# A change to a kernel

A Trainium2 kernel in raw Bass. Each change is traced through the code before it is run; then its result is given, and at the end why.

## The inputs

From the reference program:

~~~python
kernel_name = 'mk_seq_preln_d2_jaxref_r8_d9a99d'
~~~

The reference program's inputs, by name, type and shape:

~~~text
L0_attn_x: float32 [4, 1024, 128]
L0_attn_Wq: float32 [128, 128]
L0_attn_Wk: float32 [128, 128]
L0_attn_Wv: float32 [128, 128]
L0_attn_Wo: float32 [128, 128]
L0_ffn_Wq: float32 [128, 512]
L0_ffn_Wk: float32 [128, 512]
L0_ffn_Wv: float32 [128, 512]
L0_ffn_Wqa: float32 [128, 64]
L0_ffn_Wqb: float32 [64, 512]
L0_ffn_Wka: float32 [128, 64]
L0_ffn_Wkb: float32 [64, 512]
L0_ffn_Wg1a: float32 [128, 16]
L0_ffn_Wg1b: float32 [16, 512]
L0_ffn_bg1: float32 [512]
L0_ffn_Wg2a: float32 [128, 16]
L0_ffn_Wg2b: float32 [16, 512]
L0_ffn_bg2: float32 [512]
L0_ffn_We: float32 [128, 4]
L0_ffn_Wga: float32 [128, 64]
L0_ffn_Wgb: float32 [64, 512]
L0_ffn_norm_w: float32 [64]
L0_ffn_Wo: float32 [512, 128]
L1_attn_Wqkv_w: float32 [128, 384]
L1_attn_Wqkv_b: float32 [384]
L1_attn_out_w: float32 [128, 128]
L1_attn_out_b: float32 [128]
L1_attn_W_static: float32 [16, 8, 8]
L1_attn_Lambda_raw: float32 [16, 8, 8]
L1_attn_Gamma: float32 [16, 8, 8]
L1_attn_gate_w1: float32 [128, 64]
L1_attn_gate_b1: float32 [64]
L1_attn_gate_w2: float32 [64, 16]
L1_attn_gate_b2: float32 [16]
L1_ffn_Wg: float32 [16, 128]
L1_ffn_We_gate: float32 [16, 64, 128]
L1_ffn_We_up: float32 [16, 64, 128]
L1_ffn_We_down: float32 [16, 128, 64]
L1_ffn_Ws_gate: float32 [256, 128]
L1_ffn_Ws_up: float32 [256, 128]
L1_ffn_Ws_down: float32 [128, 256]
L1_ffn_Wsg: float32 [1, 128]
~~~

## The kernel

This version passes the check below. Parts that the changes do not touch are left out, as marked.

~~~python
from contextlib import ExitStack
import numpy as np
import concourse.bass as bass
from concourse import mybir
ALU = mybir.AluOpType
ACT = mybir.ActivationFunctionType
AX = mybir.AxisListType
F32 = mybir.dt.float32
BF16 = mybir.dt.bfloat16
P = 128
BANK = 512
EPS = 1e-5
HEADS, HD = 16, 8
GROUP = 4
GROUPS = HEADS // GROUP
WINDOW = 64
GLA_HEADS, GLA_D = 8, 64
PAIRS = GLA_HEADS // 2
GLA_CHUNK = 64
ROUTES = 4
# ... lines 21 to 25 left out
SPLIT = 3
# ... lines 27 to 29 left out
class Signal:
    def __init__(self, sem, known):
        self.sem, self.known, self.count, self.at = sem, known, 0, {}
    def up(self, event, by=1):
        self.count += by
        self.at[event] = self.count
        return self.sem
# ... lines 37 to 41 left out
    def wait_ge(self, signal, event):
        value = signal.value(event)
        if value > self.passed.get(signal, 0):
            self.passed[signal] = value
            self.e.wait_ge(signal.sem, value)
def constant_columns():
    r = np.arange(P)[:, None]
    c = np.arange(P)[None, :]
    mid = (r < GLA_CHUNK) * np.ones((1, 1))
# ... lines 51 to 86 left out
def build(nc, x_in, packed, x_out, place, batches, T, known):
    sizes = {k: a.shape[1] for k, a in packed.items()}
    NT = T // P
# ... lines 90 to 93 left out
    with ctx:
# ... lines 95 to 99 left out
        pe, dv, ac, gp, sp = (Queue(e) for e in (nc.tensor, nc.vector, nc.scalar, nc.gpsimd, nc.sync))
# ... lines 101 to 104 left out
        def carve(shape, dt=F32):
            n = int(np.prod(shape[1:]))
            words = n if dt == F32 else (n + 1) // 2
            ap = arena[0:shape[0], used[0]:used[0] + words]
            used[0] += words
            assert used[0] <= ARENA, used[0]
            if dt != F32:
                ap = ap.bitcast(dt)
            if len(shape) > 2:
                names = "abcdef"[:len(shape) - 1]
                ap = ap.rearrange(f"p ({' '.join(names)}) -> p {' '.join(names)}", **dict(zip(names, shape[1:])))
            return ap
        def w(name, a=0, b=None):
            layer, first, rows, cols = place[name]
# ... lines 119 to 133 left out
        scratch = {s: nc.dram_tensor(f"scratch_{s}", (batches, SPLIT, P, T), BF16, kind="Internal").ap() for s in "qk"}
        whole = {s: nc.dram_tensor(f"whole_{s}", (batches, P, T), F32, kind="Internal").ap() for s in "qk"}
        weights_in = {k: signal(f"weights_in_{k}") for k in "kastbcd"}
        x_in_done = [signal(f"x_in_{b}") for b in range(batches)]
        constants_made = signal("constants_made")
# ... lines 139 to 144 left out
        def sp_load_x(b):
            for n in range(0, NT, 4):
                tiles = slice(b * NT + n, b * NT + n + 4)
                nc.sync.dma_start(x[:, tiles, :], x_dram[:, tiles, :]).then_inc(x_in_done[b].up("all", 16), 16)
        def sp_load_constants_early(staged):
            nc.sync.dma_start(staged[:, 0:sizes["s"]], packed["s"]).then_inc(weights_in["s"].up("all", 16), 16)
        def sp_load_constants_late(staged):
            nc.sync.dma_start(staged[:, sizes["s"]:sizes["s"] + sizes["t"]], packed["t"]).then_inc(
                weights_in["t"].up("all", 16), 16)
        def act_constants_early(staged):
            ac.wait_ge(weights_in["k"], "all")
            for v, t in ident_bf.items():
                nc.scalar.activation(t[:, :], ident, ACT.Copy, scale=v).then_inc(constants_made.up(v), 1)
            ac.wait_ge(weights_in["s"], "all")
            for n in BF_EARLY:
                first = place[n][1]
                nc.scalar.activation(w3[n][:, :], staged[:, first:first + place[n][3]], ACT.Copy).then_inc(
                    constants_made.up("early"), 1)
        def act_constants_late(staged):
            ac.wait_ge(weights_in["t"], "all")
            for n in BF_LATE:
                first = sizes["s"] + place[n][1]
                nc.scalar.activation(w3[n][:, :], staged[:, first:first + place[n][3]], ACT.Copy).then_inc(
                    constants_made.up("all"), 1)
# ... lines 169 to 180 left out
        def dve_norm_stats(s, b):
            if s == "a":
                dv.wait_ge(x_in_done[b], "all")
# ... lines 184 to 200 left out
        def act_norm(s, b):
            nc.scalar.preload_act_table_set("natural_log_exp_and_others")
            ac.wait_ge(weights_in["k"], "all")
# ... lines 204 to 209 left out
        def dve_norm_tiles(s, b, h):
            dv.wait_ge(norm_step, (s, b, 3))
            for n in range(4 * h, 4 * h + 4):
                if len(xn_order) >= 4:
                    dv.wait_ge(xn_turned, xn_order[-4])
                xn_order.append((s, b, n))
                nc.vector.tensor_scalar(xn[n % 4][:, :], x[:, b * NT + n, :], moments[:, n, 0:1], rstd[:, 3, n:n + 1],
                                        ALU.subtract, ALU.mult).then_inc(xn_made.up((s, b, n)), 1)
        def pool_norm_tiles(s, b, h):
            gp.wait_ge(norm_step, (s, b, 3))
            for n in range(4 * h, 4 * h + 4):
                if len(xn_order) >= 4:
                    gp.wait_ge(xn_turned, xn_order[-4])
                xn_order.append((s, b, n))
                nc.gpsimd.tensor_scalar(xn[n % 4][:, :], x[:, b * NT + n, :], moments[:, n, 0:1], rstd[:, 3, n:n + 1],
                                        ALU.subtract, ALU.mult).then_inc(xn_made.up((s, b, n)), 1)
        def pe_norm_turn(s, b, h, ps):
            pe.wait_ge(weights_in["k"], "all")
# ... lines 228 to 235 left out
        PARTS = ((0, 0), (0, 1), (0, 2), (1, 0), (1, 1), (2, 0))
        PLACES = {"q": (((0, 3, 1),), ((3, 2, 1),), ((5, 1, 1),)), "k": (((0, 2, 3), (5, 1, 1)), ((1, 2, 3),), ((2, 1, 1),))}
        SCORE = len(PARTS) * HD
        SHIFT = SCORE + SPLIT
        EIGHT = HEADS // 2
        SIDES = EIGHT // 2
        TILE_PAIRS = NT // 2
        a_stacks = {s: [carve([P, HEADS // 2, T], BF16) for i in range(2)] for s in "qk"}
        a_parts = {s: carve([P, SPLIT, T], BF16) for s in "qk"}
# ... lines 245 to 247 left out
        a_neg = carve([P, NT, SPLIT * EIGHT], BF16)
        a_neg_rest = carve([P, NT, EIGHT])
        a_neg_T = [carve([SPLIT * EIGHT, T], BF16) for i in range(2)]
        a_probs = [carve([P, 2 * BANK]) for i in range(3)]
        o_T = carve([P, GROUPS, T])
        a_odd = carve([P, 2, T + WINDOW])
# ... lines 254 to 259 stand in the diff
                                                         signal("a_low_made"))
        a_scratch_there = {s: signal(f"a_scratch_there_{s}") for s in "qk"}
        a_stack_there = {(i, e): signal(f"a_stack_there_{i}{e}") for i in range(2) for e in range(2)}
        a_shift_there = [signal(f"a_shift_there_{i}") for i in range(2)]
        a_valued, a_values_made = signal("a_valued"), signal("a_values_made")
        a_row_scored, a_max_taken, a_neg_step = signal("a_row_scored"), signal("a_max_taken"), signal("a_neg_step")
        a_neg_turned, a_neg_T_made = signal("a_neg_turned"), signal("a_neg_T_made")
        a_key_scored, a_weights_made, a_weighed = signal("a_key_scored"), signal("a_weights_made"), signal("a_weighed")
        a_odd_copied = signal("a_odd_copied")
        a_summed, a_turned, a_att_step = signal("a_summed"), signal("a_turned"), signal("a_att_step")
        a_att_turned, a_attT_made, a_mixed, a_added = (signal("a_att_turned"), signal("a_attT_made"), signal("a_mixed"),
                                                       signal("a_added"))
        def window_order():
            units = [(b, e) for b in range(batches) for e in range(2)]
# ... lines 274 to 285 stand in the diff
                if u > 1:
# ... lines 287 to 311 stand in the diff
                    done += 1
# ... lines 313 to 327 stand in the diff
            for item in order:
                if item[0] in on_ring:
                    slot[item] = slots[len(slot) % len(slots)]
            unit = lambda b, e: 2 * b + e
            step_of = lambda b, e, m: unit(b, e) * NT + m
            step_at = lambda i: (i // NT // 2, i // NT % 2, i % NT)
            half = lambda r, rows: slice(64 * r, 64 * r + rows)
            pair_of = lambda e, i: SIDES * e + i
            both = lambda ap: ap.rearrange("p (r c) -> p r c", r=2)
            def pe_wait_free(item):
                kind, b = item[0], item[1]
                if kind == "turn":
# ... lines 340 to 346 left out
                elif kind == "S":
                    pe.wait_ge(a_neg_T_made, item[1:3])
                elif kind == "W":
                    pe.wait_ge(a_weights_made, item)
                elif kind == "V":
# ... lines 352 to 359 left out
            def pe_program():
                taken = []
                pe.wait_ge(weights_in[s], "all")
                pe.wait_ge(a_sums_cleared, "all")
                def masks(ps, names):
                    for c in range(2):
                        for r in range(2):
                            nc.tensor.matmul(ps[half(c, 64), r * BANK:(r + 1) * BANK].rearrange("p (i c) -> p i c", c=P),
                                             ident_bf[2.0 ** 60][half(r, 64), 64 * r:64 * r + 64],
                                             w3[names[c]][half(r, 64), :].unsqueeze(1).to_broadcast([64, SIDES, P]),
                                             start=True, stop=False, skip_group_check=True)
                for item in order:
                    kind = item[0]
                    ps = slot.get(item)
                    if ps is not None:
                        if len(taken) >= len(slots):
                            pe_wait_free(taken[-len(slots)])
                        taken.append(item)
                    if kind == "turn":
# ... lines 379 to 393 left out
                    elif kind == "M":
                        _, b, e, n = item
                        qs, ks = a_stacks["q"][b % 2], a_stacks["k"][b % 2]
                        pe.wait_ge(constants_made, "early")
                        pe.wait_ge(a_stack_there[b % 2, e], (b, e))
                        masks(ps, ("win_first" if n == 0 else "win_row", "win_row"))
                        for i in range(SIDES):
# ... lines 401 to 417 left out
                    elif kind == "W":
                        _, b, e, m = item
                        qs, ks = a_stacks["q"][b % 2], a_stacks["k"][b % 2]
                        pe.wait_ge(a_shift_there[unit(b, e) % 2], (b, e))
# ... lines 422 to 433 left out
                    elif kind == "V":
# ... lines 435 to 438 left out
                        for r in range(2):
                            for i in range(SIDES):
# ... lines 441 to 449 left out
                    elif kind == "att":
# ... lines 451 to 453 left out
                        for n in (2 * p, 2 * p + 1):
                            for g in range(GROUPS):
                                o = (n % 2) * BANK + g * P
                                mm = nc.tensor.transpose(ps[:, o:o + P], o_T[:, g, n * P:(n + 1) * P], ident)
# ... lines 458 to 471 left out
            def dve_program():
                for ps in slots:
                    nc.vector.memset(ps[:, :], 0.0).then_inc(a_sums_cleared.up("all"), 1)
                for item in order:
# ... lines 476 to 485 left out
                    elif kind in ("q", "k"):
                        b = item[1]
                        dv.wait_ge(a_split, (kind, b, "high"))
                        if b:
                            dv.wait_ge(a_low_made, (kind, b - 1))
                        nc.vector.tensor_tensor(a_rest[kind][:, :], ps[:, :], a_parts[kind][:, 0, :], ALU.subtract).then_inc(
# ... lines 492 to 499 left out
                            a_values_made.up((b, h)), 1)
                    elif kind == "M":
                        _, b, e, n = item
                        u = unit(b, e)
                        dv.wait_ge(a_row_scored, item)
                        if u >= 2:
# ... lines 506 to 517 stand in the diff
                        nc.vector.tensor_tensor(o_T[:, 2 * e:2 * e + 2, m * P:(m + 1) * P], even, a_odd[:, :, m * P:(m + 1) * P],
                                                ALU.add).then_inc(a_summed.up(u), 1)
                    elif kind == "att":
                        _, b, p = item
                        view = ps[:, :].rearrange("p (h c) -> p h c", c=32)
                        inv, at = a_inv[p % 2], a_att[p % 2]
                        dv.wait_ge(a_turned, (b, p))
# ... lines 525 to 530 left out
                        nc.vector.tensor_tensor(at[:, :].rearrange("p (h d) -> p h d", d=HD), view[:, :, 0:HD],
                                                inv[:, :].unsqueeze(2).to_broadcast([P, 2 * HEADS, HD]), ALU.mult).then_inc(
# ... lines 533 to 539 left out
            def act_program():
                for item in order:
# ... lines 542 to 545 left out
                    elif kind == "turn":
# ... lines 547 to 550 left out
                    elif kind in ("q", "k"):
                        b = item[1]
                        ac.wait_ge(a_projected, (kind, b))
                        if b:
                            ac.wait_ge(a_scratch_there[kind], b - 1)
                        nc.scalar.activation(a_parts[kind][:, 0, :], ps[:, :], ACT.Copy).then_inc(
                            a_split.up((kind, b, "high")), 1)
                    elif kind == "mid":
                        _, b, side = item
                        ac.wait_ge(a_rest_made, (side, b))
# ... lines 561 to 567 stand in the diff
                        ac.wait_ge(a_neg_turned, (b, e))
                        if u >= 2:
# ... lines 570 to 583 stand in the diff
                        if u >= 3:
                            ac.wait_ge(a_weighed, step_at(u - 3))
                        nc.scalar.activation(a_probs[u % 3][:, :], ps[:, :], ACT.Exp, scale=ATT_SCALE).then_inc(
                            a_weights_made.up(item), 1)
                    elif kind == "D":
                        _, b, e, m = item
                        u = step_of(b, e, m)
                        cols = min(P, T - m * P - WINDOW)
                        first = m * P + WINDOW
# ... lines 593 to 595 left out
                        nc.scalar.activation(a_odd[:, :, first:first + cols],
                                             both(slot["V", b, e, m][:, BANK:BANK + 2 * P])[:, :, 0:cols],
                                             ACT.Copy).then_inc(a_odd_copied.up(u), 1)
                    elif kind == "tp" and item[2] < TILE_PAIRS:
                        _, b, p = item
                        ac.wait_ge(a_att_turned, (b, p))
                        if p >= 2:
                            ac.wait_ge(a_mixed, (b, p - 2))
                        elif b:
                            ac.wait_ge(a_mixed, (b - 1, TILE_PAIRS - 2 + p))
                        nc.scalar.activation(a_attT[p % 2][:, :], ps[:, 0:2 * P], ACT.Copy).then_inc(a_attT_made.up((b, p)), 1)
# ... lines 607 to 643 stand in the diff
                    for first in (32, 96):
                        nc.gpsimd.memset(words(a_stacks["k"][i][first:first + 32, :, :]), TWO_ONES).then_inc(
                            a_cleared.up((("shift", i) if first == 96 else ("shift", i, first))), 1)
                        gp.wait_ge(a_cleared, ("shift", i) if first == 96 else ("shift", i, first))
                    nc.gpsimd.memset(a_values[i][:, :, :, HD:HD + 1], 1.0).then_inc(a_cleared.up(("ones", i)), 1)
                    gp.wait_ge(a_cleared, ("ones", i))
                    if i == 0:
                        nc.gpsimd.memset(a_odd[:, :, 0:WINDOW], 0.0).then_inc(a_cleared.up("first"), 1)
                        gp.wait_ge(a_cleared, "first")
                        for side in "qk":
                            pool_low(side, 0)
                            gp.wait_ge(a_low_made, (side, 0))
                for item in order:
# ... lines 657 to 659 left out
                    elif kind == "mid" and item[1]:
                        pool_low(item[2], item[1])
                    elif kind == "M" and item[3] == NT - 1:
                        _, b, e, n = item
                        u = unit(b, e)
                        part = lambda a: a_neg[:, :, :].rearrange("p n (r a i) -> p n r a i", r=2, a=SPLIT)[:, :, :, a, :]
# ... lines 666 to 678 left out
            def pool_low(side, b):
                gp.wait_ge(a_split, (side, b, "mid"))
                gp.wait_ge(a_rest_made, (side, b))
                if b:
                    gp.wait_ge(a_scratch_there[side], b - 1)
                nc.gpsimd.tensor_tensor(a_parts[side][:, 2, :], a_rest[side][:, :], a_parts[side][:, 1, :],
                                        ALU.subtract).then_inc(a_low_made.up((side, b)), 1)
# ... lines 686 to 691 left out
        PARTS = ((0, 0), (0, 1), (1, 0), (1, 1), (0, 2), (2, 0))
        SCORE = len(PARTS) * HD
        SHIFT = SCORE + SPLIT
# ... lines 695 to 698 left out
        c_parts = carve([P, SPLIT, T], BF16)
        c_values = [carve([P, NT, HEADS, HD + 1]) for i in range(2)]
        c_max = carve([P, NT, 2, HEADS])
        c_neg = carve([P, NT, SPLIT * GROUP], BF16)
        c_neg_rest = carve([P, NT, GROUP])
        c_neg_T = [carve([SPLIT * GROUP, T], BF16) for i in range(2)]
# ... lines 705 to 738 left out
        KEY_STEPS = [(c, j) for c in range(HALVES) for j in range((c + 1) * BANK // P)]
        def causal_order():
            units = [(b, g) for b in range(batches) for g in range(GROUPS)]
            maxima = lambda u: [("M", *u, n, k) for n in range(NT) for k in range(len(causal_pieces(n)))]
            loads = lambda b, side: [[("L", b, side, i)] for i in range(len(PARTS) // 2)]
# ... lines 744 to 754 left out
            ahead = []
            for u in range(1, len(units)):
                rows = maxima(units[u])
# ... lines 758 to 761 left out
            lead, taken, done = 14, 0, 0
            ratio = (len(maxima(units[0])) + 1) / (2 * len(KEY_STEPS))
            late = None
            side = [[] for u in units for k in KEY_STEPS]
            for b in range(batches):
                at = b * GROUPS * len(KEY_STEPS)
# ... lines 768 to 785 left out
            for b, g in units:
                for k, (c, j) in enumerate(KEY_STEPS):
# ... lines 788 to 797 left out
                    late = ("V", b, g, c, j)
# ... lines 799 to 801 left out
        def causal():
# ... lines 803 to 814 left out
            unit = lambda b, g: b * GROUPS + g
# ... lines 816 to 818 left out
            def pe_wait_free(item):
# ... lines 820 to 822 left out
                elif kind in ("q", "k"):
                    pe.wait_ge(c_split, (kind, b, "high"))
# ... lines 825 to 847 left out
            def pe_program():
                taken = []
                pe.wait_ge(weights_in[s], "all")
                pe.wait_ge(constants_made, "all")
                for item in order:
                    kind = item[0]
                    ps = slot.get(item)
                    if ps is not None:
                        if len(taken) >= 3:
                            pe_wait_free(taken[-3])
# ... lines 858 to 927 left out
                    elif kind == "W":
                        _, b, g, c, j, i = item
                        pe.wait_ge(c_shift_there[unit(b, g) % 2], (b, g))
# ... lines 931 to 946 left out
                    elif kind == "V":
# ... lines 948 to 952 left out
                        pe.wait_ge(c_sums_cleared, "all")
# ... lines 954 to 992 left out
            def dve_program():
                for i in range(2):
                    nc.vector.memset(acc[i][:, :], 0.0).then_inc(c_sums_cleared.up("all"), 1)
                dv.wait_ge(weights_in[s], "all")
# ... lines 997 to 1002 left out
                for item in order:
# ... lines 1004 to 1011 left out
                    elif kind in ("q", "k") and item[1] == 0:
                        dv.wait_ge(c_split, (kind, 0, "high"))
# ... lines 1014 to 1016 left out
                        dv.wait_ge(c_split, (kind, 0, "mid"))
# ... lines 1018 to 1020 left out
                    elif kind == "gate2":
# ... lines 1022 to 1026 left out
                        nc.vector.tensor_tensor(alpha[:, :, :], ps[:, 0:NT * HEADS].rearrange("p (n h) -> p n h", h=HEADS),
                                                w("c_gb2_row").unsqueeze(1).to_broadcast([P, NT, HEADS]), ALU.add).then_inc(
# ... lines 1029 to 1040 left out
                    elif kind == "v":
                        _, b, h = item
                        dv.wait_ge(c_valued, (b, h))
                        if b >= 2:
                            dv.wait_ge(c_weighed, ("V", b - 2, GROUPS - 1, *KEY_STEPS[-1]))
# ... lines 1046 to 1050 left out
                    elif kind == "M":
# ... lines 1052 to 1063 left out
                        if n == NT - 1 and k == len(causal_pieces(n)) - 1:
                            dv.wait_ge(c_max_taken, item)
                            late = c_max[:, NT // 2:NT, :, g * GROUP:(g + 1) * GROUP]
                            nc.vector.tensor_tensor(late[:, :, 0, :], late[:, :, 0, :], late[:, :, 1, :], ALU.min).then_inc(
# ... lines 1068 to 1074 left out
                    elif kind == "att":
                        _, b, p = item
                        view = ps[:, :].rearrange("p (n h c) -> p n h c", n=2, c=32)
                        share, at = c_share[p % 2], c_att[p % 2]
# ... lines 1079 to 1091 left out
                        nc.vector.tensor_tensor(
                            at[:, :, :].rearrange("p n (h d) -> p n h d", d=HD), view[:, :, :, 0:HD],
                            share[:, :, :].unsqueeze(3).to_broadcast([P, 2, HEADS, HD]), ALU.mult).then_inc(
# ... lines 1095 to 1102 left out
            def act_program():
                nc.scalar.preload_act_table_set("natural_log_exp_and_others")
                ac.wait_ge(weights_in[s], "all")
# ... lines 1106 to 1108 left out
                for item in order:
# ... lines 1110 to 1152 left out
                    elif kind == "beta":
                        b = item[1]
                        ac.wait_ge(c_gate_mm, (b, 3))
                        ac.wait_ge(c_gate_mm, (min(b + 1, batches - 1), 2))
                        nc.scalar.activation(c_beta_T[:, :], ps[:, :], ACT.Copy).then_inc(c_gate_act.up((b, "beta")), 1)
                    elif kind == "S":
# ... lines 1159 to 1163 left out
                        nc.scalar.activation(c_neg_T[u % 2][:, :], ps[0:SPLIT * GROUP, :], ACT.Copy).then_inc(
# ... lines 1165 to 1196 left out
            def sp_fetch(b, j):
                for side in "kq":
                    row = whole[side][b].rearrange("(r j p) t -> j r p t", r=2, j=HD)[j]
# ... lines 1200 to 1207 left out
            def sp_program():
                for item in order:
# ... lines 1210 to 1218 left out
                    elif kind == "L":
# ... lines 1220 to 1224 left out
                        for i in (2 * k, 2 * k + 1):
                            rows = scratch[side][b, PARTS[i]["qk".index(side)]].rearrange("(r d p) t -> r d (p t)", r=2, d=HD)
                            for r in range(2):
                                first = 64 * r + i * HD
# ... lines 1229 to 1231 left out
                    elif kind == "S":
# ... lines 1233 to 1235 left out
                        for r in range(2):
                            for p in range(2):
                                first = (2 * r + p) * SPLIT
# ... lines 1239 to 1372 left out
        def dve_first_largest(key, scores, eq, run, out, top, keep):
            n = scores.shape[2]
            flat = lambda ap: ap.rearrange("p a b -> p (a b)")
# ... lines 1376 to 1411 left out
        up, dn = two([P, BANK]), two([P, BANK])
# ... lines 1413 to 1445 left out
        def gla_order():
            norms = lambda b: [("norm", b), ("root", b), ("turn", b, 0), ("turn", b, 1)]
            gates = lambda b, h: [("gate", b, h, k) for k in range(PAIRS // 2)]
            ahead = lambda n: [("vk", n), ("sum", n, 0), ("mx", n), ("soft", n), ("routed", n), ("sum", n, 1), ("qk1", n),
# ... lines 1450 to 1469 left out
            for i in range(TILES):
# ... lines 1471 to 1475 left out
                for k, items in enumerate(beside(i // NT, i % NT)):
                    at = 4 + 6 * k
# ... lines 1478 to 1480 left out
        def gla():
# ... lines 1482 to 1540 left out
            def pe_program():
                taken = []
# ... lines 1543 to 1545 left out
                for item in order:
# ... lines 1547 to 1580 left out
                    elif kind == "z":
                        b, h = half_of(t)
                        pe.wait_ge(low_made, (b, h))
                        for i in range(2):
                            rows = slice(64 + 32 * i, 96 + 32 * i)
# ... lines 1586 to 1588 left out
                    elif kind == "mx":
                        hot, first, weight = (o[t // NT % 2][:, tok(t)] for o in (hot_T, hot1_T, w_T))
# ... lines 1591 to 1715 left out
            def dve_program():
                for item in order:
# ... lines 1718 to 1749 left out
                    elif kind == "mx":
# ... lines 1751 to 1755 left out
                        nc.vector.tensor_tensor(
                            mixed[:, P:P + 2 * ROUTES].rearrange("p (k r) -> p k r", k=2),
                            route_hot[t // NT % 2][:, t % NT, :].unsqueeze(1).to_broadcast([P, 2, ROUTES]),
                            w("half").unsqueeze(2).to_broadcast([P, 2, ROUTES]), ALU.mult).then_inc(
# ... lines 1760 to 1810 left out
                    elif kind == "sc":
# ... lines 1812 to 1818 left out
                        nc.vector.tensor_tensor(
                            masked[i][:, :].rearrange("p (h c) -> p h c", c=P), ps[:, :].rearrange("p (h c) -> p h c", c=P),
                            mask.unsqueeze(1).to_broadcast([P, GLA_HEADS, P]), ALU.mult).then_inc(gla_masked.up((t, i)), 1)
                    elif kind == "kv":
                        p0 = 2 * item[2]
                        src = ps[:, :].rearrange("p (a c) -> p a c", a=2)[:, :, 0:DENSE * GLA_D]
                        flat = lambda ap: ap[:, p0:p0 + 2, :, :].rearrange("p a r d -> p a (r d)")
                        dv.wait_ge(kv_mm, (t, item[2]))
                        if t % NT:
                            dv.wait_ge(state_decayed, t)
                            nc.vector.tensor_tensor(flat(state), src, flat(state_mid), ALU.add).then_inc(
                                state_step.up((t, "state", item[2])), 1)
                        else:
                            if t:
                                dv.wait_ge(state_decayed, t - 1)
                            nc.vector.tensor_copy(flat(state), src).then_inc(state_step.up((t, "state", item[2])), 1)
# ... lines 1835 to 1859 left out
            def act_program():
                for item in order:
# ... lines 1862 to 1871 left out
                    elif kind == "rows_hot":
                        rows = SPLIT * ROUTES
                        ac.wait_ge(gla_cleared, "all")
# ... lines 1875 to 1877 left out
                        nc.scalar.activation(hot_T[t % 2][0:rows, :], ps[0:rows, :], ACT.Copy).then_inc(
                            rows_made.up("first"), 1)
                        nc.scalar.activation(hot1_T[t % 2][0:rows, :], ps[0:rows, :], ACT.Copy,
                                             scale=w("route_first", 0, 1)[0:rows, :]).then_inc(rows_made.up((kind, t)), 1)
                    elif kind == "rows_w":
                        rows = SPLIT * ROUTES
                        ac.wait_ge(rows_turned, (kind, t))
                        nc.scalar.activation(w_T[t % 2][0:rows, :], ps[0:rows, :], ACT.Copy).then_inc(
                            rows_made.up((kind, t)), 1)
                    elif kind == "low":
                        _, b, h = item
                        ac.wait_ge(low_mm, (b, h))
                        ac.wait_ge(weights_in["b"], "all")
# ... lines 1891 to 1938 left out
                    elif kind == "sum":
# ... lines 1940 to 1948 left out
                        d, first = (1, 0) if i == 0 else (ROUTES, 1)
# ... lines 1950 to 1970 left out
            def pool_program():
                for t in (*w_T, *hot_T, *hot1_T):
                    nc.gpsimd.memset(t[:, :], 0.0).then_inc(gla_cleared.up("rows"), 1)
                nc.gpsimd.memset(keep4[:, :, :], 1.0).then_inc(gla_cleared.up("keep"), 1)
                gp.wait_ge(gla_cleared, "keep")
                nc.gpsimd.memset(keep4[:, :, 0:1], 0.0).then_inc(gla_cleared.up("all"), 1)
                for item in order:
# ... lines 1978 to 1982 left out
                    elif kind == "qk2" and t % NT:
# ... lines 1984 to 1987 left out
                        for r in range(ROUTES):
                            nc.gpsimd.tensor_tensor(
                                pair_cols(q2m[t % 2][:, r, :]), pair_cols(q2[t % 2][:, :]),
                                hot_b[:, r * P:(r + 1) * P].unsqueeze(1).to_broadcast([P, PAIRS, P]), ALU.mult).then_inc(
# ... lines 1992 to 2038 left out
        def moe():
# ... lines 2040 to 2048 left out
            items = list(index)
# ... lines 2050 to 2060 left out
            def pe_program():
                taken = []
                left = None
                pe.wait_ge(weights_in["d"], "all")
# ... lines 2065 to 2075 left out
                for item in order:
                    kind = item[0]
                    ps = slot.get(item)
                    if ps is not None:
                        if len(taken) >= 3:
                            pe_wait_free(taken[-3])
# ... lines 2082 to 2091 left out
                    elif kind == "rows":
                        b = item[1]
                        pe.wait_ge(route_step, ((s, b), "part", SPLIT - 1))
# ... lines 2095 to 2097 left out
                    elif kind == "hidden":
# ... lines 2099 to 2106 left out
                        pe.wait_ge(constants_made, "all")
                        if index[item]:
                            pe.wait_ge(hidden_step, (items[index[item] - 1], "weighed"))
# ... lines 2110 to 2117 left out
            def dve_first(b, ps):
# ... lines 2119 to 2130 left out
                dv.wait_ge(moe_cleared, "all")
# ... lines 2132 to 2158 left out
            def dve_program():
                for item in order:
# ... lines 2161 to 2168 left out
                    elif kind == "second":
                        dve_second(item[1])
                    elif kind == "hidden":
# ... lines 2172 to 2180 left out
                        if i >= 3:
                            dv.wait_ge(downed, items[i - 3])
                        nc.vector.tensor_tensor(hid[i % 3][:, :], a, spread[:, :], ALU.mult).then_inc(
                            hidden_step.up((item, "weighed")), 1)
                        if f == 0 and i:
                            dve_add(items[i - 1])
                    elif kind == "flush":
                        dve_add(items[-1])
# ... lines 2189 to 2194 left out
            def act_program():
                for item in order:
# ... lines 2197 to 2200 left out
                    elif kind == "turn":
# ... lines 2202 to 2205 left out
                    elif kind == "logits":
# ... lines 2207 to 2209 left out
                        if b:
                            ac.wait_ge(route_step, ((s, b - 1), "part", SPLIT - 1))
                        nc.scalar.activation(moe_w[:, :, EXPERTS], lg[:, :, EXPERTS], ACT.Exp, scale=-1.0).then_inc(
                            shared_gate.up(b), 1)
                    elif kind == "rows":
# ... lines 2215 to 2219 left out
                    elif kind == "hidden":
                        i = index[item]
                        ac.wait_ge(hidden_mm, (item, "gate"))
                        if i >= 2:
                            ac.wait_ge(hidden_step, (items[i - 2], "weighed"))
                        nc.scalar.activation(act[i % 2][:, :], ps[:, 0:BANK], ACT.Silu).then_inc(silu_made.up(item), 1)
            def pool_program():
                nc.gpsimd.memset(keep16[:, :, :], 1.0).then_inc(moe_cleared.up("ones"), 1)
                nc.gpsimd.memset(moe_rows[:, :, :], 0.0).then_inc(moe_cleared.up("rows"), 1)
                gp.wait_ge(moe_cleared, "ones")
                nc.gpsimd.memset(keep16[:, :, 0:1], 0.0).then_inc(moe_cleared.up("all"), 1)
            def sp_program():
                for item in items:
                    _, b, h, f = item
                    if f == MOE_TILES - 1:
                        tiles = slice(b * NT + 4 * h, b * NT + 4 * h + 4)
                        sp.wait_ge(moe_added, (b, h))
                        nc.sync.dma_start(out_dram[:, tiles, :], x[:, tiles, :]).then_inc(stored.up("all", 16), 16)
            pe_program()
            dve_program()
# ... lines 2240 to 2252 stand in the diff
        gla()
        end_of_stage("b")
        sp_load("d")
        causal()
        end_of_stage("c")
        moe()
        sp.wait_ge(stored, "all")
    return {name: dict(s.at) for name, s in signals.items()}
def pack(parts):
    place, width = {}, {}
    for name, a in parts.items():
# ... lines 2264 to 2266 left out
    out = {layer: np.zeros((P, n), np.float32) for layer, n in width.items()}
    for name, a in parts.items():
        layer, first, rows, cols = place[name]
        out[layer][:rows, first:first + cols] = a
    return out, place
def weight_columns(i):
    rows = lambda a: a.reshape(-1, P, a.shape[1]).transpose(1, 0, 2).reshape(P, -1)
# ... lines 2274 to 2285 left out
    first = np.zeros((P, 2 * P), np.float32)
    second = np.zeros((P, 2 * BANK), np.float32)
    one = np.zeros(P, np.float32)
    for a, name in ((0, "qa"), (low, "ka"), (P, "ga"), (P + low, "g1a"), (P + low + 32, "g2a")):
        first[:, a:a + i[f"L0_ffn_W{name}"].shape[1]] = i[f"L0_ffn_W{name}"]
    second[0:low, 0:BANK], second[low:, 0:BANK], second[0:low, BANK:] = (
        i["L0_ffn_Wqb"], i["L0_ffn_Wkb"], i["L0_ffn_Wgb"][:, by_bank])
    for a, name in ((low, 1), (low + 32, 2)):
        second[a:a + lr, BANK:], second[a + lr, BANK:] = i[f"L0_ffn_Wg{name}b"], i[f"L0_ffn_bg{name}"]
        one[a + lr] = 1
    down = np.concatenate([i["L1_ffn_We_down"].transpose(0, 2, 1).reshape(-1, P), i["L1_ffn_Ws_down"].T], 0)
    return {
# ... lines 2298 to 2300 left out
        "b_first": first, "b_second": second, "b_one": col(one),
        "b_we": i["L0_ffn_We"], "b_norm": col(np.tile(i["L0_ffn_norm_w"], 2)), "b_wo": rows(i["L0_ffn_Wo"][by_bank]),
# ... lines 2303 to 2313 left out
        "d_down": rows(down),
    }
def dram(nc, shape, packed):
    x_in = nc.dram_tensor("x_in", shape, F32, kind="ExternalInput").ap()
    w_in = {k: nc.dram_tensor(f"w_{k}", a.shape, F32, kind="ExternalInput").ap() for k, a in packed.items()}
    x_out = nc.dram_tensor("x_out", shape, F32, kind="ExternalOutput").ap()
    return x_in, w_in, x_out
def kernel(**inputs):
    import concourse.bacc as _bacc
    from concourse.bass_utils import run_bass_kernel_spmd as _run
    i = {k: np.asarray(v) for k, v in inputs.items()}
    x = np.ascontiguousarray(i["L0_attn_x"])
    packed, place = pack({**constant_columns(), **weight_columns(i)})
    B, T = x.shape[0:2]
# ... lines 2328 to 2333 left out
~~~

## The check

Each version is built for the chip and then run in the instruction-level simulator with its race detector on. The run must end, and the outputs must be finite and agree with the reference within bounds. A version can fail by a data race, a semaphore race, a deadlock, NaN or inf, wrong values, a read of memory that it has not written, or a refusal by the build. The simulator fills memory that was never written with NaN and refuses most reads of bytes that still belong to an earlier tile.

## Change 1, to the kernel above

~~~diff
--- before.py
+++ after.py
@@ -254,6 +254,7 @@
         a_att = [carve([P, 2 * P]) for i in range(2)]
         a_attT = [carve([P, 2 * P]) for i in range(2)]
         a_inv = [carve([P, 2 * HEADS]) for i in range(2)]
+        a_staged = carve([P, sizes["s"] + sizes["t"]])
         a_scratch = {s: nc.dram_tensor(f"a_scratch_{s}", (batches, len(PARTS), P, T), BF16, kind="Internal").ap() for s in "qk"}
         a_cleared, a_sums_cleared = signal("a_cleared"), signal("a_sums_cleared")
         a_projected, a_split, a_rest_made, a_low_made = (signal("a_projected"), signal("a_split"), signal("a_rest_made"),
@@ -274,12 +275,9 @@
             maxima = lambda u: [("M", *u, n) for n in range(NT)]
             project = lambda b: [[("norm", b)], [("root", b), ("tiles", b, 0)], [("turn", b, 0), ("tiles", b, 1)],
                                  [("turn", b, 1)], [("q", b)], [("mid", b, "q"), ("k", b)], [("mid", b, "k")]]
+            writes = lambda b: [("write", b, "q"), ("write", b, "k")]
             loads = lambda b, e: [("L", b, "q", e), ("L", b, "k", e)]
             flat = lambda steps: [i for step in steps for i in step]
-            second, rows = project(1), maxima(units[0])
-            order = (flat(project(0)) + loads(0, 0) + loads(0, 1) + [("late",), ("v", 0, 0), ("v", 0, 1)] + flat(second[:4])
-                     + rows[0:4] + second[4] + rows[4:6] + second[5] + rows[6:] + [("S", *units[0])] + second[6]
-                     + loads(1, 0) + loads(1, 1))
             ahead = []
             for u in range(1, len(units)):
                 rows = maxima(units[u])
@@ -287,25 +285,33 @@
                     rows.insert(2, ("S", *units[u - 1]))
                 ahead += rows
             ahead.append(("S", *units[-1]))
+            lead = 5
+            second, rows = project(1), maxima(units[0])
+            order = (flat(project(0)) + writes(0) + loads(0, 0) + loads(0, 1) + [("v", 0, 0), ("v", 0, 1)] + flat(second[:4])
+                     + rows[0:4] + second[4] + rows[4:6] + second[5] + rows[6:] + [("S", *units[0])] + second[6]
+                     + writes(1) + loads(1, 0) + loads(1, 1) + ahead[:lead])
             steps = 2 * batches * NT
             side = [[] for k in range(steps + NT)]
             for b in range(batches):
                 at = 2 * b * NT
                 if b + 1 < batches:
-                    side[at + 1].append(("v", b + 1, 0))
-                    side[at + 2].append(("v", b + 1, 1))
+                    side[at].append(("v", b + 1, 0))
+                    side[at + 1].append(("v", b + 1, 1))
                 if b + 2 < batches:
                     for i, items in enumerate(project(b + 2)):
-                        side[at + 3 + i] += items
-                    side[at + NT + 2] += loads(b + 2, 0)
-                    side[at + 2 * NT + 1] += loads(b + 2, 1)
+                        side[at + i + (b == 0)] += items
+                    side[at + 6].append(("write", b + 2, "q"))
+                    side[at + 7].append(("write", b + 2, "k"))
+                    side[at + NT] += loads(b + 2, 0)
+                    side[at + 2 * NT] += loads(b + 2, 1)
                 for p in range(TILE_PAIRS):
                     side[at + NT + 2 * p + 3].append(("att", b, p))
                     side[at + NT + 2 * p + 4].append(("tp", b, p))
                 side[at + 2 * NT + 3].append(("tp", b, TILE_PAIRS))
-            lead, taken, done = 4, 0, 0
+            side[3].append(("late",))
+            taken, done = lead, 0
             ratio = (NT + 1) / NT
-            late = None
+            late = added = None
             for b, e in units:
                 for m in range(NT):
                     order.append(("W", b, e, m))
@@ -313,15 +319,17 @@
                     while taken < len(ahead) and taken < (done + lead) * ratio:
                         order.append(ahead[taken])
                         taken += 1
+                    if added:
+                        order.append(("E", *added))
                     if late:
-                        order += [late, ("D", *late[1:])]
-                    late = ("V", b, e, m)
+                        order += [("V", *late), ("D", *late)]
+                    late, added = (b, e, m), late
                     order += side[done - 1]
-            return order + [late, ("D", *late[1:])] + flat(side[steps:])
+            order += [("E", *added), ("V", *late), ("D", *late), ("E", *late)]
+            return order + flat(side[steps:])
         def window():
             s = "a"
             order = window_order()
-            flat = lambda ap: ap.rearrange("p g t -> p (g t)")
             on_ring = ("turn", "q", "k", "v", "M", "S", "W", "V", "att", "tp")
             slots = [*ring, accs]
             slot = {}
@@ -506,12 +514,11 @@
                             dv.wait_ge(a_neg_step, (b - 1, e, 1))
                         nc.vector.tensor_reduce(a_max[u % 2][:, n, :], ps[:, :].rearrange("p (h c) -> p h c", c=P), AX.X,
                                                 ALU.max, negate=True).then_inc(a_max_taken.up(item), 1)
-                    elif kind == "D":
+                    elif kind == "E":
                         _, b, e, m = item
                         u = step_of(b, e, m)
                         even = both(slot["V", b, e, m][:, 0:2 * P])
                         dv.wait_ge(a_odd_copied, u)
-                        dv.wait_ge(constants_made, "all")
                         dv.wait_ge(a_cleared, "first")
                         if b:
                             dv.wait_ge(a_turned, (b - 1, m // 2))
@@ -561,7 +568,7 @@
                         nc.scalar.activation(a_parts[side][:, 1, :], a_rest[side][:, :], ACT.Copy).then_inc(
                             a_split.up((side, b, "mid")), 1)
                     elif kind == "late":
-                        act_constants_late(flat(o_T))
+                        act_constants_late(a_staged)
                     elif kind == "S":
                         _, b, e = item
                         u = unit(b, e)
@@ -570,14 +577,6 @@
                             ac.wait_ge(a_shift_there[u % 2], (b - 1, e))
                         nc.scalar.activation(a_neg_T[u % 2][:, :], ps[0:SPLIT * EIGHT, :], ACT.Copy).then_inc(
                             a_neg_T_made.up((b, e)), 1)
-                        ac.wait_ge(a_neg_T_made, (b, e))
-                        for r in range(2):
-                            for a in range(SPLIT):
-                                row = 64 * r + SCORE + a
-                                first = (r * SPLIT + a) * SIDES
-                                nc.scalar.dma_start(a_stacks["q"][b % 2][row:row + 1, SIDES * e:SIDES * (e + 1), :],
-                                                    a_neg_T[u % 2][first:first + SIDES, :]).then_inc(
-                                    a_shift_there[u % 2].up((b, e), 16), 16)
                     elif kind == "W":
                         u = step_of(*item[1:4])
                         ac.wait_ge(a_key_scored, item)
@@ -607,37 +606,47 @@
             def sp_program():
                 for item in order:
                     kind = item[0]
-                    if kind in ("q", "k"):
-                        b = item[1]
+                    if kind == "write":
+                        _, b, side = item
                         for a in range(SPLIT):
                             if a < 2:
-                                sp.wait_ge(a_split, (kind, b, ("high", "mid")[a]))
+                                sp.wait_ge(a_split, (side, b, ("high", "mid")[a]))
                             else:
-                                sp.wait_ge(a_low_made, (kind, b))
-                            for first, n, apart in PLACES[kind][a]:
-                                blocks = a_scratch[kind][b].rearrange("i x t -> x i t")[
+                                sp.wait_ge(a_low_made, (side, b))
+                            for first, n, apart in PLACES[side][a]:
+                                blocks = a_scratch[side][b].rearrange("i x t -> x i t")[
                                     :, first:first + (n - 1) * apart + 1:apart, :]
-                                nc.sync.dma_start(blocks, a_parts[kind][:, a, :].unsqueeze(1).to_broadcast([P, n, T])).then_inc(
-                                    a_scratch_there[kind].up(b, 16), 16)
+                                nc.sync.dma_start(blocks, a_parts[side][:, a, :].unsqueeze(1).to_broadcast([P, n, T])).then_inc(
+                                    a_scratch_there[side].up(b, 16), 16)
                     elif kind == "late":
-                        sp_load_constants_late(flat(o_T))
-                    elif kind == "turn" and item[1:] == (1, 0):
-                        for b in range(2, batches):
+                        sp_load_constants_late(a_staged)
+                        for b in range(3, batches):
                             sp_load_x(b)
                         sp_load("b")
+                    elif kind == "S":
+                        _, b, e = item
+                        u = unit(b, e)
+                        sp.wait_ge(a_neg_T_made, (b, e))
+                        for r in range(2):
+                            for a in range(SPLIT):
+                                row = 64 * r + SCORE + a
+                                first = (r * SPLIT + a) * SIDES
+                                nc.sync.dma_start(a_stacks["q"][b % 2][row:row + 1, SIDES * e:SIDES * (e + 1), :],
+                                                  a_neg_T[u % 2][first:first + SIDES, :]).then_inc(
+                                    a_shift_there[u % 2].up((b, e), 16), 16)
                     elif kind == "L":
                         _, b, side, e = item
                         sp.wait_ge(a_cleared, ("shift", b % 2))
                         if b >= 2:
                             sp.wait_ge(a_key_scored, ("W", b - 2, e, NT - 1))
-                        elif b:
-                            sp.wait_ge(a_shift_there[0], (0, 0))
                         sp.wait_ge(a_scratch_there[side], b)
                         rows = a_scratch[side][b].rearrange("i (d r e p) t -> r e (i d) (p t)", r=2, e=2, d=HD)
                         for r in range(2):
                             nc.sync.dma_start(
                                 a_stacks[side][b % 2][half(r, SCORE), SIDES * e:SIDES * (e + 1), :].rearrange("x p t -> x (p t)"),
                                 rows[r, e]).then_inc(a_stack_there[b % 2, e].up((b, e), 16), 16)
+                        if item == ("L", 1, "k", 1):
+                            sp_load_x(2)
             def pool_program():
                 words = lambda ap: ap.rearrange("p h t -> p (h t)").bitcast(F32)
                 for i in range(2):
@@ -2240,13 +2249,12 @@
             act_program()
             pool_program()
             sp_program()
-        staged = o_T[:, :, :].rearrange("p g t -> p (g t)")
         sp_load_x(0)
         sp_load("k")
         sp_load("a")
-        sp_load_constants_early(staged)
+        sp_load_constants_early(a_staged)
         sp_load_x(1)
-        act_constants_early(staged)
+        act_constants_early(a_staged)
         window()
         end_of_stage("a")
         sp_load("c")
~~~

### Trace

1. The diff, hunk by hunk.
   - `a_staged`: a new fp32 arena tensor of `sizes["s"] + sizes["t"]` columns.
   - `window_order`: new `write` items. `lead` goes from 4 to 5, and the first 5 of `ahead` move into the prologue. Side steps shift, and `("late",)` moves to `side[3]`. A new `E` item trails each `V` by one step.
   - `flat` is dropped from `window`.
   - DVE: the summing branch is keyed `E` instead of `D`, without its wait on `constants_made`.
   - ACT: the late constants read `a_staged`. The shift DMAs and one wait leave the `S` branch.
   - SP: `write`, `late`, `S` and `L` are rewritten, and x loads are moved.
   - End of build: the early constants are staged in `a_staged`.

2. Staging. Who writes `a_staged` before ACT reads it? `sp_load_constants_early(a_staged)` fills columns 0 to `sizes["s"]`, and ACT waits on `weights_in["s"]`. The late load fills the rest, and ACT waits on `weights_in["t"]`. The DVE wait on `constants_made, "all"` protected `o_T` while it held staged constants. `o_T` no longer holds them, so dropping it is sound. `causal` waits on `constants_made, "all"` itself. The size of `a_staged` and the arena total cannot be formed from the printed lines.

3. Shift DMAs on SP. Does SP read `a_neg_T` before ACT writes it? `sp.wait_ge(a_neg_T_made, (b, e))` closes that. ACT's reuse of `a_neg_T[u % 2]` still waits on `a_shift_there` for `u >= 2`. Readers of the written rows wait with `pe.wait_ge(a_shift_there[...], (b, e))`. The operands are SBUF to SBUF on an HWDGE queue with no cast, which the Trainium skill allows there. Closed.

4. Writes and loads. In `write`, SP waits on `high`, `mid` and `a_low_made`, which covers each part it reads. For batch 2 (b = 0), `mid q` and `k` are in side[6], before `("write", 2, "q")`; `mid k` is in side[7], before `("write", 2, "k")`. `L` still waits on `a_cleared`, on `a_key_scored` for `b >= 2`, and on `a_scratch_there`. The removed `elif b` wait named batch 0's shift, while `L` for batch 1 writes `a_stacks[...][1]`, a different buffer. Closed.

5. The number of slots. `slots = [*ring, accs]`. `causal` and `moe` use `taken[-3]` on the ring, so the ring has 3. A slot holds two banks (`r * BANK:(r + 1) * BANK`, r in 0..1; `M` views it as 8 heads of 128 columns). Three plus `accs` make 4 slots, 8 banks, which is all of PSUM by the Trainium skill's page on PSUM. PE reuses a slot after `pe_wait_free(taken[-len(slots)])`, that is, the item four ring items earlier. `o_T` tiles and two halves of 4 give NT = 8.

6. The new lifetime of a `V` slot. At step s the order is W(s), ahead items, E(s-2), V(s-1), D(s-1), side[s]. At step s+1 it is W(s+1), ahead items, E(s-1). E(s-1) on DVE reads `slot["V", ...][:, 0:2 * P]`, so V(s-1)'s slot is held past side[s], W(s+1) and the ahead items. If V sits at ring position k, does an item at k+4 precede E? With at most three ring items between, none does.

7. First trips. Ahead items stop at `(done + 5) * 9 / 8`. At done = 3 the bound is 9.0, and taken goes 8 to 9. After V(0) come `v 1 1`, W(2) and one `M`: three items, safe. A middle trip, s = 5: `q`, W(6), and at done = 7 the bound 13.5 takes 13 to 14: three, safe. Two ahead items are added at done = 4, 12 and 20. Done = 12 follows side[10], which is empty of ring items, so that is three as well.

8. Where batches meet, s = 16. For b = 1, at = 16: `side[at].append(("v", 2, 0))` when a batch 2 exists, and `sp_load_x(2)` presumes one. For b = 0, `side[at + NT + 2 * p + 4]` with p = 2 is side[16]: `("tp", 0, 2)`. Both kinds are in `on_ring`. Order from there: V(15) at k, `v 2 0` at k+1, `tp 0 2` at k+2 (loads take no slot), W(17) at k+3. At done = 18 the bound is 25.875, and taken goes 25 to 26. Unit 1 has 8 ahead items and later units 9, since `if u > 1` inserts an `S`; so index 25 is the last of unit 3, M(1, 1, 7). It takes k+4, V(15)'s slot.

9. Who releases that slot? The `V` branch of `pe_wait_free` is left out. E is the reader of the even half, and its completion is `a_summed`; with D's copy it must be covered for the slot to be reused safely, and E also waits on `a_odd_copied`. So PE at M(1, 1, 7) waits for E(15). DVE walks the same `order`: it meets M(1, 1, 7) first and does `dv.wait_ge(a_row_scored, item)`, which PE signals only after scoring that item. E(15) comes after it on DVE's in-order queue. PE waits for DVE and DVE waits for PE.

10. Can something break the cycle? ACT's D(15) comes before, so `a_odd_copied` is satisfied, but E(15) is still behind M on DVE. Earlier, the sum followed V at once under `D`, ahead of side items and of M, so the same ring count was harmless. The following steps 17 (`v 2 1`, `att 0 3`), 18 and 19 hold two ring items as well.

11. Weighing. Staging, shift DMAs and loads close on their waits. The delayed `E` forms a PE–DVE cycle at step 17 on every schedule, given that a `V` slot is freed by the sum. Were it freed by the copy alone, M would overwrite bytes E still reads, but that is less likely. The forecast is a deadlock.

Verdict before the run: it deadlocks (chance of passing: 10 in 100).

### Result

The version deadlocked.

~~~text
DeadlockException: Deadlock detected!
simulate(): machine quiescent with 43 timeline(s) still parked — deadlock:
  core 0 I-1540: parked on SemWait { wait: SyncWait { sync_type: semaphore, id: 143, ant_name: Some("a_summed"), wait_mode: sem_ge_imm, wait_value: Some(16), wait_reg: None }, receive_overhead_ns: 29 }
  core 0 I-1557: parked on Device
~~~

## Trying a fix

Step 9 found this. `a_summed` rises by one per `E`, so the parked wait for 16 wants `E` of step 15, (0, 1, 7). `E` must precede the ahead items: that keeps its one-step delay, yet leaves at most three ring items after its `V`.

~~~diff
--- before.py
+++ after.py
@@ -317,9 +317,9 @@
                     order.append(("W", b, e, m))
                     done += 1
+                    if added:
+                        order.append(("E", *added))
                     while taken < len(ahead) and taken < (done + lead) * ratio:
                         order.append(ahead[taken])
                         taken += 1
-                    if added:
-                        order.append(("E", *added))
                     if late:
                         order += [("V", *late), ("D", *late)]
~~~

No `side` entry holds more than two ring items. With the next `W` that makes three between a `V` and its `E`, so the item that reuses the slot, at k+4, comes after `E` in the order. `att` still follows the sums it needs, and each `D` still precedes its `E`. The count has no spare item, and the left-out waits or a race hidden behind the deadlock remain the risk. A pass is likely. Chance of passing: 83 in 100.

The patched version passed the check.

The pass confirms that moving `("E", *added)` ahead of the `while` loop ends the deadlock, with no race or wrong value behind it; the patched version was not run on a chip. It cures the fault. The rest of change 1 stays. What is given up is only that a step's `ahead` items could stand before the sum on VectorE's queue.

## Why change 1 failed

TensorE may not wait, before it takes a slot again, for a reader that stands behind a wait for that taker, or for later TensorE work, on the reader's own queue. Here `M(1, 1, 7)` took the slot ahead of `E(15)` in the one order list, and VectorE waits for the score of that `M` before it reaches `E(15)`. The order is surely free of this cycle when the taker stands behind the last reader. The rule comes from the code. Before the change the sum stood directly behind V under `D`, ahead of all side items. The Trainium skill gives VectorE a strict FIFO queue and lists unsatisfiable waits among causes of hangs, so a chip would hang too (not run).

The trace in hindsight. The forecast of the trace was right. Steps 8 and 9 decided it.

Step 8 is false in "`v 2 0` at k+1, `tp 0 2` at k+2": the b = 0 pass fills `side[16]` first, so `tp 0 2` is k+1 and `v 2 0` is k+2; k+4 is unchanged.

Step 10 holds, though not at V(15) itself: in the old order `v 2 0` stood in `side[17]`, so V(15) was followed by three ring items (`tp 0 2`, W(17), one `ahead` item) before the next step's weighing. A count of four came, for one, after V(16) (`att 0 3`, `v 2 0`, W(18), one `ahead` item), and was harmless there because the sum stood directly behind V.

Step 5's ring size and step 9's `V` branch rested on left-out lines. The parked wait on `a_summed`, together with the pass of the patched version, bears out that the sum frees the slot, and it fits four slots.

To carry over. When a change delays the last reader of a rotating slot in an order list that all engines walk, count the slot-taking items emitted between the writer and that reader at the fullest step. A count below the number of slots is enough. At a higher count, look at whether the reader's engine must wait for the taker, or for later work of the taker's engine, before it reaches the reader; if it must, the two deadlock.
